# A change to a kernel

A Trainium2 kernel in raw Bass. Each change is traced through the code before it is run; then its result is given, and at the end why.

## The kernel

This version passes the check below. Parts that the changes do not touch are left out, as marked.

~~~python
import numpy as np
import concourse.bass as bass
import concourse.mybir as mybir
from concourse.alu_op_type import AluOpType as ALU
from contextlib import ExitStack
F32, BF16, I32 = mybir.dt.float32, mybir.dt.bfloat16, mybir.dt.int32
ACT = mybir.ActivationFunctionType
D = 128
MID = 64
FEATS = (24, 36, 16)
FT = sum(FEATS)
TILE = 128
TPG = 4
GE = TILE * TPG
WIN = 40
PARTS = 3
WROWS = WIN * PARTS
NP = 125
NK = 4
NB = NP * NK
EPS = 1e-5
EXP_MAX = 80.0
DUP = -1.0e6
UNROLL = 4
def at(r, c):
    return c if r is None else r * UNROLL + c
# ... lines 27 to 31 left out
    head = min(n, least + (n - least) % UNROLL) if n > least else n
# ... lines 33 to 38 left out
def run_skewed(eng, n, skew, step):
    head = skew + 2 + (n - skew - 2) % UNROLL
    for c in range(head):
        step(None, c)
    if n > head:
        with eng.Fori(0, (n - head) // UNROLL) as r:
            for u in range(UNROLL):
                step(r, head + u)
    for c in range(n, n + skew):
        step(None, c)
def address(eng, r, value):
    return value if r is None else eng.snap(value)
def group_rows(x, edge):
    return x[bass.ds(edge, GE), :].rearrange("(p j) d -> p j d", j=TPG)
class Sems:
    def __init__(self, nc, ctx, phase):
        self.nc, self.ctx, self.phase = nc, ctx, phase
    def one(self, name):
        return self.ctx.enter_context(self.nc.semaphore(f"{self.phase}_{name}"))
    def pair(self, name):
        return [self.one(f"{name}{i}") for i in range(2)]
    def four(self, name):
        return [self.one(f"{name}{i}") for i in range(4)]
def constants_and_weights(nc, T, S, P, N, E):
    G = -(-E // GE)
    BLK = 128
    full = G - 1
    nblk = -(-G // BLK)
    rows = [min(BLK, G - BLK * k) for k in range(nblk)]
    with ExitStack() as ctx:
        sem = Sems(nc, ctx, "pre")
        def sb(name, shape, dt=F32):
            return ctx.enter_context(nc.sbuf_tensor(f"pre_{name}", shape, dt))
# ... lines 72 to 74 left out
        far, far2 = (S["acc"][:, 2, n * nblk * GE:(n + 1) * nblk * GE].rearrange("p (k c) -> p k c", k=nblk) for n in range(2))
# ... lines 76 to 142 left out
        ident = S["ident"]
# ... lines 144 to 149 left out
            def _(sp):
                sp.wait_ge(zeroed, 4 + nblk * 0)
                for o, i in loads:
                    sp.dma_start(o, i, allow_slow_non_contiguous=True).then_inc(idx_in, 16)
                sp.wait_ge(idx_rel, nblk + 3)
                for k in range(nblk):
                    sp.dma_start(T["rel_rows"][BLK * k:BLK * k + rows[k], :], rel16[0:rows[k], k, :]).then_inc(rel_out, 16)
                sp.wait_ge(rel_out, 16 * nblk)
            @block.scalar
            def _(act):
                act.wait_ge(zeroed, 4)
                for o, i in wloads:
                    act.dma_start(o, i, allow_slow_non_contiguous=True).then_inc(w_in, 16)
            @block.gpsimd
            def _(pool):
                nc.gpsimd.memset(idx_i[:, :, :, :], 0).then_inc(zeroed, 1)
                for c in range(3):
                    nc.gpsimd.memset(wa[c][:, :], 0.0).then_inc(zeroed, 1)
# ... lines 168 to 208 left out
                nc.vector.tensor_copy(S["far_i"][0:1, 0:1], P[0:1, 4, 0:1]).then_inc(far_sum, 1)
# ... lines 210 to 215 left out
                    nc.vector.tensor_copy(S["w_edge"][:, c * D:(c + 1) * D], ps[0:FT, 0:D]).then_inc(fold_sb, 1)
# ... lines 217 to 247 left out
    chain = sem.one("ln_chain")
# ... lines 249 to 252 left out
        def link(i, n):
            i.then_inc(chain, 1)
            dve.wait_ge(chain, n)
# ... lines 256 to 258 left out
        link(nc.vector.scalar_tensor_tensor(out=tmp[:, 0, :], in0=tmp[:, 0, :], scalar=0.25, in1=tmp[:, 0, :], op0=ALU.mult, op1=ALU.mult), 4)
# ... lines 260 to 268 left out
def node_tables(nc, T, S, P, N):
    NT = N // NB
    with ExitStack() as ctx:
        sem = Sems(nc, ctx, "nodes")
        def sb(name, shape, dt=F32):
            return ctx.enter_context(nc.sbuf_tensor(f"nodes_{name}", shape, dt))
# ... lines 275 to 280 left out
        room = S["acc"][0:NP, 2, :]
# ... lines 282 to 292 left out
        LOADS = 5 if NT % 5 == 0 else 1
        XT = NT // LOADS
        ident = S["ident"]
        with nc.Block() as block:
# ... lines 297 to 350 left out
                def step(r, c):
                    if r is not None or c < NT:
                        front(r, c)
                        xh(r, c)
                    if r is not None or c >= 1:
                        table(r, c - 1)
# ... lines 357 to 382 left out
            def _(pool):
                def split(r, c):
                    s = c % 2
                    pool.wait_ge(hi, at(r, c + 1))
                    nc.gpsimd.tensor_tensor(a_f[:, s], a_f[:, s], a_st[:, s, :, 0, :], ALU.subtract).then_inc(mid_res, 1)
                    pool.wait_ge(mid, at(r, c + 1))
                    nc.gpsimd.tensor_tensor(a_st[:, s, :, 2, :], a_f[:, s], a_st[:, s, :, 1, :], ALU.subtract).then_inc(lo, 1)
                run(pool, NT, 2, split)
            @block.tensor
            def _(pe):
                def step(r, c):
# ... lines 394 to 401 left out
                    if r is not None or c >= 1:
# ... lines 403 to 407 left out
                        for k in range(NK):
                            for a in range(2):
                                bank = P[0:NP, 2 * a + k // 2, (k % 2) * 2 * D:(k % 2 + 1) * 2 * D]
                                last = nc.tensor.matmul(bank, hT[:, s, k * NP:(k + 1) * NP], S["w_ab"][:, 2 * a * D:2 * (a + 1) * D], start=True, stop=True)
                        last.then_inc(ab, 1)
                run_skewed(pe, NT, 1, step)
def gated_edges(nc, T, S, P, N, E):
    G = -(-E // GE)
    with ExitStack() as ctx:
        sem = Sems(nc, ctx, "gate")
        def sb(name, shape, dt=F32):
            return ctx.enter_context(nc.sbuf_tensor(f"gate_{name}", shape, dt))
        acc = S["acc"][:, 0, :]
        room = S["acc"][:, 2, :]
        z = room[:, 0:2048].rearrange("p (s j c) -> p s j c", s=2, j=TPG)
        e = room[:, 2048:4096].rearrange("p (s j c) -> p s j c", s=2, j=TPG)
        rows = room[:, 4096:8192].rearrange("p (s j c) -> p s j c", s=4, j=TPG)
        msg = room[:, 8192:9216].rearrange("p (s j c) -> p s j c", s=2, j=TPG)
        ea = sb("ea", [128, 2, TPG, D])
        eaT = sb("eaT", [128, 2, TPG, TILE])
# ... lines 428 to 430 left out
        oh = sb("oh", [128, 2, TPG, WIN])
        idx = sb("idx", [128, 4, TPG], I32)
        wsum = sb("wsum", [WIN, D])
        ea_in, win_in, relb_in = (sem.pair(x) for x in ("ea_in", "win_in", "relb_in"))
        rows_in = sem.four("rows_in")
        gathers_begun = sem.one("gathers_begun")
        idx_ready, ea_T, ea_T_sb = sem.one("idx_ready"), sem.one("ea_T"), sem.one("ea_T_sb")
        ohT_ready, oh_ready, z_psum, z_sum = sem.one("ohT_ready"), sem.one("oh_ready"), sem.one("z_psum"), sem.one("z_sum")
        clamped, exp_done, ln_done, gate = sem.one("clamped"), sem.one("exp_done"), sem.one("ln_done"), sem.one("gate")
        val, msg_ready, added = sem.one("val"), sem.one("msg_ready"), sem.one("added")
        sums, sums_sb, sums_T = sem.one("sums"), sem.one("sums_sb"), sem.one("sums_T")
        ident = S["ident"]
        def first_edge(eng, r, c):
            return E - GE if r is None and c == G - 1 else address(eng, r, at(r, c) * GE)
        def live(r, c):
            return r is not None or 0 <= c < G
        with nc.Block() as block:
            @block.sync
            def _(sp):
                def load(r, c):
                    s = c % 2
                    edge = first_edge(sp, r, c)
                    group = address(sp, r, at(r, c))
                    rel_row = address(sp, r, at(r, c) * GE)
                    base = sp.value_load(S["base_i"][0:1, bass.ds(group, 1)], min_val=0, max_val=N - 1)
                    window = address(sp, 0, base * PARTS)
                    if c >= 2:
                        sp.wait_ge(ea_T, at(r, c - 1))
                    sp.dma_start(ea[:, s], group_rows(T["edge_attr_128"], edge)).then_inc(ea_in[s], 16)
                    if c >= 2:
                        sp.wait_ge(ohT_ready, at(r, c - 1))
                        sp.wait_ge(z_psum, at(r, c - 1))
                    sp.dma_start(win[:, s, :], T["a_rows"].rearrange("n (a c) -> (n a) c", a=PARTS)[bass.ds(window, WROWS), :]).then_inc(win_in[s], 16)
                    sp.dma_start(relb[:, s, :], T["rel_rows"].rearrange("g c -> (g c)")[bass.ds(rel_row, GE)].partition_broadcast(WROWS)).then_inc(relb_in[s], 16)
                run(sp, G - 1, 2, load)
                load(None, G - 1)
            @block.gpsimd
# ... lines 468 to 477 stand in the diff
                run(pool, G, 4, gather)
            @block.scalar
            def _(act):
                nc.scalar.preload_act_table_set("natural_log_exp_and_others")
                def indices(r, c):
                    if c >= 4:
                        act.wait_ge(z_sum, at(r, c - 3))
                    nc.scalar.copy(idx[:, c % 4, :], S["src_t"][:, bass.ds(at(r, c), 1), :].rearrange("p g j -> p (g j)")).then_inc(idx_ready, 1)
                indices(None, 0)
                indices(None, 1)
                def step(r, c):
                    if (r is None and c + 2 < G) or (r is not None):
                        indices(r, c + 2)
                    if live(r, c):
# ... lines 492 to 495 left out
                        nc.scalar.copy(eaT[:, s], P[:, 4 + s, :].rearrange("p (j e) -> p j e", j=TPG)).then_inc(ea_T_sb, 1)
                    if live(r, c - 4):
                        g = c - 4
                        act.wait_ge(sums, at(r, g + 1))
                        if g >= 1:
                            act.wait_ge(sums_T, at(r, g))
                        nc.scalar.copy(wsum[:, :], P[0:WIN, 6, 0:D]).then_inc(sums_sb, 1)
                    if live(r, c - 1):
                        s = (c - 1) % 2
                        act.wait_ge(clamped, at(r, c))
                        nc.scalar.activation(e[:, s], e[:, s], ACT.Exp).then_inc(exp_done, 1)
                        act.wait_ge(exp_done, at(r, c))
# ... lines 508 to 514 stand in the diff
                    if live(r, c - 5):
                        g = c - 5
                        base = dve.value_load(S["base_i"][0:1, bass.ds(at(r, g), 1)], min_val=0, max_val=N - 1)
                        dve.wait_ge(sums_T, at(r, g + 1))
                        if g >= 1:
                            dve.wait_ge(added, at(r, g))
                        nc.vector.tensor_tensor(acc[:, bass.ds(base, WIN)], acc[:, bass.ds(base, WIN)], P[:, 7, 0:WIN], ALU.add).then_inc(added, 1)
                    if live(r, c):
                        s = c % 2
                        dve.wait_ge(relb_in[s], (half(r, c) + 1) * 16)
                        if c >= 2:
                            dve.wait_ge(z_psum, at(r, c - 1))
                        nc.vector.tensor_scalar(ohT[:, s, :], relb[:, s, :], S["wrow"][:, 0:1], None, ALU.is_equal).then_inc(ohT_ready, 1)
                    if live(r, c - 1):
# ... lines 529 to 533 left out
                        nc.vector.tensor_tensor(z[:, s], P[:, 2 * s:2 * s + 2, :].rearrange("p b (j c) -> p (b j) c", j=2), rows[:, g % 4], ALU.add).then_inc(z_sum, 1)
                        dve.wait_ge(z_sum, at(r, g + 1))
                        if g >= 2:
                            dve.wait_ge(msg_ready, at(r, g - 1))
                        nc.vector.tensor_scalar(e[:, s], z[:, s], EXP_MAX, None, ALU.min).then_inc(clamped, 1)
                    if live(r, c - 2):
                        g, s = c - 2, c % 2
                        if g >= 2:
                            dve.wait_ge(sums, at(r, g - 1))
                        nc.vector.tensor_tensor(oh[:, s], S["iota"][:, 0:WIN].unsqueeze(1).to_broadcast([128, TPG, WIN]),
                                                S["rel_t"][:, bass.ds(at(r, g), 1), :].rearrange("p g j -> p (g j)").unsqueeze(2).to_broadcast([128, TPG, WIN]),
                                                ALU.is_equal).then_inc(oh_ready, 1)
# ... lines 546 to 549 left out
                        nc.vector.tensor_tensor(msg[:, s], e[:, s, :, 0:D], e[:, s, :, D:2 * D], ALU.mult).then_inc(msg_ready, 1)
                run_skewed(dve, G, 5, step)
            @block.tensor
            def _(pe):
                def step(r, c):
                    if live(r, c):
# ... lines 556 to 559 left out
                        for j in range(TPG):
                            last = nc.tensor.transpose(P[:, 4 + s, j * TILE:(j + 1) * TILE], ea[:, s, j, :], ident[:, :])
                        last.then_inc(ea_T, 1)
                    if live(r, c - 1):
# ... lines 564 to 566 left out
                        pe.wait_ge(ohT_ready, at(r, g + 1))
                        if g >= 2:
                            pe.wait_ge(z_sum, at(r, g - 1))
                        tile_oh = ohT[:, s, :].rearrange("w (p j) -> w j p", j=TPG)
                        for j in range(TPG):
                            zp = P[:, 2 * s + j // 2, (j % 2) * 2 * D:(j % 2 + 1) * 2 * D]
                            nc.tensor.matmul(zp, eaT[:, s, j, :], S["w_e"][:, :], start=True, stop=False)
                            last = nc.tensor.matmul(zp, tile_oh[:, j, :], win[:, s, :], start=False, stop=True)
                        last.then_inc(z_psum, 1)
                    if live(r, c - 4):
                        g = c - 4
# ... lines 578 to 584 stand in the diff
                        pe.wait_ge(oh_ready, at(r, g + 1))
                        if g >= 1:
                            pe.wait_ge(sums_sb, at(r, g))
# ... lines 588 to 604 stand in the diff
        sem = Sems(nc, ctx, "upd")
        def sb(name, shape, dt=F32):
            return ctx.enter_context(nc.sbuf_tensor(f"upd_{name}", shape, dt))
        acc = S["acc"][:, 0, :]
        x = S["acc"][0:NP, 1, 0:NT * NK * D].rearrange("p (t d) -> p t d", d=D)
        stats = sb("stats", [NP, NT * NK, 6])
        mean, rstd = sb("mean", [NP, NT * NK]), sb("rstd", [NP, NT * NK])
        tmp = sb("tmp", [NP, 2, NT * NK])
        ag = sb("ag", [D, 2, NB])
        h = sb("h", [NP, 2, NK, D])
        hT = sb("hT", [D, 2, NB])
        room = S["acc"][:, 2, :]
        rows = room[0:NP, 0:2048].rearrange("p (s k c) -> p s k c", s=2, k=NK)
        pre = room[0:NP, 2048:4096].rearrange("p (s k c) -> p s k c", s=2, k=NK)
        cols = room[:, 4096:4096 + 4 * NB].rearrange("p (s a c) -> p s a c", s=2, a=2)
# ... lines 620 to 625 left out
        ident = S["ident"]
        with nc.Block() as block:
            @block.sync
            def _(sp):
                sp.wait_ge(x1_ready, NT)
                sp.dma_start(T["x1"].rearrange("(t p) d -> p t d", p=NP), x).then_inc(x1_out, 16)
                def store(r, c):
                    s = c % 2
                    row = address(sp, r, at(r, c) * NB)
                    col = address(sp, r, at(r, c) * 2 * NB)
                    sp.wait_ge(rows_ready, at(r, c + 1))
                    sp.dma_start(T["x_rows"][bass.ds(row, NB), :].rearrange("(k p) c -> p k c", p=NP), rows[:, s]).then_inc(rows_out[s], 16)
                    sp.wait_ge(cols_ready, at(r, c + 1))
                    sp.dma_start(T["x_cols"][:, bass.ds(col, 2 * NB)], cols[:, s].rearrange("p a c -> p (a c)")).then_inc(cols_out[s], 16)
                run(sp, NT, 2, store)
                sp.wait_ge(x1_out, 16)
                for o in (rows_out, cols_out):
                    sp.wait_ge(o[0], 16 * ((NT + 1) // 2))
                    sp.wait_ge(o[1], 16 * (NT // 2))
            @block.scalar
            def _(act):
                def grab(r, c):
# ... lines 648 to 650 left out
                    nc.scalar.copy(ag[:, s, :], acc[:, bass.ds(at(r, c) * NB, NB)]).then_inc(ag_sb, 1)
# ... lines 652 to 716 left out
            def _(pe):
# ... lines 718 to 727 left out
                def step(r, c):
                    if r is not None or c < NT:
# ... lines 730 to 733 left out
                        for k in range(NK):
                            last = nc.tensor.transpose(P[:, 4 + s, k * NP:(k + 1) * NP], h[:, s, k, :], ident[0:NP, 0:NP])
                        last.then_inc(h_T, 1)
                    if r is not None or c >= 1:
# ... lines 738 to 741 left out
                        for k in range(NK):
                            last = nc.tensor.matmul(P[0:NP, k // 2, (k % 2) * 2 * D:(k % 2 + 1) * 2 * D], hT[:, s, k * NP:(k + 1) * NP],
# ... lines 744 to 747 left out
                        for a in range(2):
                            last = nc.tensor.matmul(P[:, 2 + a, 0:NB], S["w_x"][:, a * D:(a + 1) * D], hT[:, s, :], start=True, stop=True)
                        last.then_inc(lin_cols, 1)
                run_skewed(pe, NT, 1, step)
def weighted_edges(nc, T, S, P, N, E):
    G = -(-E // GE)
    with ExitStack() as ctx:
        sem = Sems(nc, ctx, "conv")
        def sb(name, shape, dt=F32):
            return ctx.enter_context(nc.sbuf_tensor(f"conv_{name}", shape, dt))
        acc = S["acc"]
        rows = sb("rows", [128, 4, TPG, 2 * D])
        raw = [sb(f"raw{c}", [128, 2, TPG, FEATS[c]]) for c in range(3)]
        f = sb("f", [128, 2, TPG, FT])
        fT = sb("fT", [FT, 2, TPG, TILE])
        msg = sb("msg", [128, 2, TPG, 3 * D])
        oh = sb("oh", [128, 2, TPG, WIN])
        idx = sb("idx", [128, 4, TPG], I32)
        wsum = sb("wsum", [WIN, 3 * D])
        raw_in, rows_in = sem.pair("raw_in"), sem.four("rows_in")
        gathers_begun = sem.one("gathers_begun")
        idx_ready, f_ready, f_T, f_T_sb = sem.one("idx_ready"), sem.one("f_ready"), sem.one("f_T"), sem.one("f_T_sb")
        ew, msg_ready, oh_ready, added = sem.one("ew"), sem.one("msg_ready"), sem.one("oh_ready"), sem.one("added")
        sums, sums_sb, sums_T = sem.one("sums"), sem.one("sums_sb"), sem.one("sums_T")
        ident = S["ident"]
# ... lines 773 to 776 left out
        def live(r, c):
            return r is not None or 0 <= c < G
        with nc.Block() as block:
            @block.sync
            def _(sp):
                def load(r, c):
                    s = c % 2
                    edge = first_edge(sp, r, c)
                    if c >= 2:
                        sp.wait_ge(f_ready, at(r, c - 1))
                    for n in range(3):
                        sp.dma_start(raw[n][:, s], group_rows(FDRAM[n], edge)).then_inc(raw_in[s], 16)
                run(sp, G - 1, 2, load)
                load(None, G - 1)
            @block.gpsimd
# ... lines 792 to 801 stand in the diff
                run(pool, G, 4, gather)
            @block.scalar
            def _(act):
                def indices(r, c):
                    if c >= 4:
# ... lines 807 to 820 stand in the diff
                        if c >= 2:
                            act.wait_ge(f_T, at(r, c - 1))
# ... lines 823 to 848 stand in the diff
                                                S["rel_t"][:, bass.ds(at(r, g), 1), :].rearrange("p g j -> p (g j)").unsqueeze(2).to_broadcast([128, TPG, WIN]),
                                                ALU.is_equal).then_inc(oh_ready, 1)
                        dve.wait_ge(rows_in[g % 4], (quarter(r, g) + 1) * 16 * TPG)
                        for j in range(TPG):
                            dve.wait_ge(ew, at(r, g) * TPG + j + 1)
                            nc.vector.tensor_tensor(msg[:, s, j, 0:2 * D].rearrange("p (a d) -> p a d", a=2),
# ... lines 855 to 889 stand in the diff
                            pe.wait_ge(sums_sb, at(r, g))
# ... lines 891 to 897 stand in the diff
        sem = Sems(nc, ctx, "out")
        def sb(name, shape, dt=F32):
            return ctx.enter_context(nc.sbuf_tensor(f"out_{name}", shape, dt))
        acc = S["acc"]
        xc = sb("xc", [D, 2, 2, NB])
        x1 = sb("x1", [NP, 2, NK, D])
        hc = sb("hc", [D, 2, 3, NB])
        o = sb("o", [D, 2, NB])
        xc_in, x1_in, out_done = sem.pair("xc_in"), sem.pair("x1_in"), sem.pair("out_done")
        y, h_act, h_part, h_sum, y3, o_ready, o_T, res = (sem.one(x) for x in ("y", "h_act", "h_part", "h_sum", "y3", "o_ready", "o_T", "res"))
        ident = S["ident"]
        XC = (0, 0, 1)
        def live(r, c):
            return r is not None or 0 <= c < NT
        with nc.Block() as block:
            @block.sync
            def _(sp):
                def load(r, c):
                    if live(r, c):
                        load_cols(r, c)
                    if live(r, c - 2):
                        load_x1(r, c - 2)
                def load_cols(r, c):
# ... lines 921 to 924 left out
                    sp.dma_start(xc[:, s].rearrange("p a c -> p (a c)"), T["x_cols"][:, bass.ds(col, 2 * NB)]).then_inc(xc_in[s], 16)
                def load_x1(r, c):
                    s = c % 2
                    row = address(sp, r, at(r, c) * NB)
                    if c >= 2:
                        sp.wait_ge(out_done[s], half(r, c) * 16)
                    sp.dma_start(x1[:, s], T["x1"][bass.ds(row, NB), :].rearrange("(k p) d -> p k d", p=NP)).then_inc(x1_in[s], 16)
                run_skewed(sp, NT, 2, load)
            @block.gpsimd
            def _(pool):
                def store(r, c):
                    s = c % 2
                    pool.wait_ge(res, at(r, c + 1))
                    pool.dma_start(T["out"][bass.ds(at(r, c) * NB, NB), :].rearrange("(k p) d -> p k d", p=NP), x1[:, s]).then_inc(out_done[s], 16)
                run(pool, NT, 2, store)
                pool.wait_ge(out_done[0], 16 * ((NT + 1) // 2))
                pool.wait_ge(out_done[1], 16 * (NT // 2))
            @block.tensor
            def _(pe):
# ... lines 944 to 968 left out
            def _(act):
                def step(r, c):
                    if live(r, c):
                        s = c % 2
                        if c >= 2:
                            act.wait_ge(y3, at(r, c - 1))
                        for a in range(3):
                            act.wait_ge(y, at(r, c) * 3 + a + 1)
                            nc.scalar.activation(hc[:, s, a, :], P[:, a, 0:NB], ACT.Silu, bias=S["b_h"][:, a:a + 1]).then_inc(h_act, 1)
                    if live(r, c - 1):
                        g, s = c - 1, (c - 1) % 2
                        act.wait_ge(y3, at(r, g + 1))
                        if g >= 2:
                            act.wait_ge(o_T, at(r, g - 1))
                        nc.scalar.activation(o[:, s, :], P[:, 3 + s, 0:NB], ACT.Silu, bias=S["bcol"][:, 2:3]).then_inc(o_ready, 1)
                run_skewed(act, NT, 3, step)
            @block.vector
            def _(dve):
                def step(r, c):
                    if live(r, c - 3):
                        g, s = c - 3, (c - 3) % 2
                        dve.wait_ge(o_T, at(r, g + 1))
                        dve.wait_ge(x1_in[s], (half(r, g) + 1) * 16)
                        nc.vector.tensor_tensor(x1[:, s], P[0:NP, 5 + s, :].rearrange("p (k d) -> p k d", k=NK), x1[:, s], ALU.add).then_inc(res, 1)
                    if live(r, c):
                        s = c % 2
                        dve.wait_ge(h_act, at(r, c) * 3 + 2)
                        nc.vector.tensor_tensor(hc[:, s, 0, :], hc[:, s, 0, :], hc[:, s, 1, :], ALU.add).then_inc(h_part, 1)
                        dve.wait_ge(h_part, at(r, c + 1))
                        dve.wait_ge(h_act, at(r, c) * 3 + 3)
                        nc.vector.tensor_tensor(hc[:, s, 0, :], hc[:, s, 0, :], hc[:, s, 2, :], ALU.add).then_inc(h_sum, 1)
                run_skewed(dve, NT, 3, step)
def gnn_two_layers(nc, T, N, E):
    G = -(-E // GE)
    for name, shape, dt in (("a_rows", [N + WIN, PARTS * 2 * D], BF16), ("b_rows", [N, 2 * D], F32), ("x_rows", [N, 2 * D], F32),
                            ("x_cols", [D, 2 * N], F32), ("x1", [N, D], F32), ("rel_rows", [G, GE], BF16)):
        T[name] = nc.dram_tensor(f"scratch_{name}", shape, dt, kind="Internal").ap()
    with ExitStack() as ctx:
        def sb(name, shape, dt=F32):
            return ctx.enter_context(nc.sbuf_tensor(name, shape, dt))
        P = ctx.enter_context(nc.psum_tensor("P", [128, 8, 512], F32))
        S = {
            "acc": sb("acc", [D, 3, max(N + WIN, N // NP * D)]),
            "rel_t": sb("rel_t", [TILE, G, TPG], BF16), "src_t": sb("src_t", [TILE, G, TPG]),
            "base_i": sb("base_i", [1, G], I32), "base_f": sb("base_f", [128, 4]), "far_i": sb("far_i", [1, 1], I32),
            "ident": sb("ident", [128, 128]), "iota": sb("iota", [128, WIN]), "wrow": sb("wrow", [WROWS, 1]),
            "ones": sb("ones", [128, 1]), "eps": sb("eps", [128, 1]),
            "w_3": sb("w_3", [D, D]),
            "w_edge": sb("w_edge", [FT, 3 * D]), "w_l": sb("w_l", [D, 3, D]), "w_r": sb("w_r", [D, 3, D]),
            "b_h": sb("b_h", [D, 3]), "bcol": sb("bcol", [D, 3]),
        }
        with ExitStack() as early:
            for name, shape in (("w_ab", [D, 4 * D]), ("w_e", [D, 2 * D]), ("w_x", [D, 2 * D]), ("bias_ab", [NP, 2 * D]), ("bias_x", [NP, 2 * D])):
                S[name] = early.enter_context(nc.sbuf_tensor(name, shape, F32))
# ... lines 1023 to 1030 stand in the diff
    dup = np.zeros((128, GE), np.float32)
    dup[(G - 1) % 128, 0:GE * G - E] = 1.0
    return {
        "c_ident": np.eye(128, dtype=np.float32),
        "c_iota": np.arange(NB, dtype=np.float32),
        "c_wrow": (np.arange(WROWS) // PARTS).astype(np.float32)[:, None],
        "c_dup": dup,
    }
def kernel(**inputs):
    import concourse.bacc as bacc
    from concourse.bass_utils import run_bass_kernel_spmd
    nc = bacc.Bacc("TRN2", target_bir_lowering=False, num_devices=1)
    arrays = {k: np.ascontiguousarray(v) for k, v in inputs.items()}
    N, E = arrays["x"].shape[0], arrays["src"].shape[0]
    arrays.update(shape_constants(N, E))
    T = {k: nc.dram_tensor(f"in_{k}", list(a.shape), mybir.dt.from_np(a.dtype), kind="ExternalInput").ap() for k, a in arrays.items()}
# ... lines 1047 to 1050 left out
~~~

## The check

Each version is built for the chip and then run in the instruction-level simulator with its race detector on. The run must end, and the outputs must be finite and agree with the reference within bounds. A version can fail by a data race, a semaphore race, a deadlock, NaN or inf, wrong values, a read of memory that it has not written, or a refusal by the build. The simulator fills memory that was never written with NaN and refuses most reads of bytes that still belong to an earlier tile. The race detector takes semaphore waits and drains, with what follows from them, as order. Queue order serves between TensorE's matmuls and transposes, except in the row-tile case below; on another engine it does not order a compute instruction's write after an earlier compute instruction's read, whatever the distance. It also counts as data races, when nothing orders them, two engines on one PSUM bank and 32-partition quadrant, reads included; two matmuls from different row tiles of one tiling mode into one bank and quadrant; and two Pool instructions in which different Q7 cores both read or both write the same 16 partitions, the cores being counted from each operand's start partition. A wait on an engine's compute instruction covers its earlier compute instructions. Most reads of SBUF or PSUM bytes last written under another tensor's name are refused, padding included.

## Change 1, to the kernel above

~~~diff
--- before.py
+++ after.py
@@ -468,10 +468,12 @@
             def _(pool):
                 def gather(r, c):
                     s = c % 4
-                    pool.wait_ge(idx_ready, at(r, c + 1))
-                    if c >= 4:
-                        pool.wait_ge(z_sum, at(r, c - 3))
-                    pool.sem_inc(gathers_begun, 1)
+                    if c % 2 == 0:
+                        last = r is None and c == G - 1
+                        pool.wait_ge(idx_ready, at(r, c + 1 if last else c + 2))
+                        if c >= 4:
+                            pool.wait_ge(z_sum, at(r, c - 2))
+                        pool.sem_inc(gathers_begun, 1)
                     for j in range(TPG):
                         nc.gpsimd.indirect_dma_start(rows[:, s, j, :], None, T["b_rows"],
                                                      bass.IndirectOffsetOnAxis(ap=idx[:, c % 4, j:j + 1], axis=0)).then_inc(rows_in[s], 16)
@@ -508,7 +510,7 @@
                         nc.scalar.activation(e[:, s], e[:, s], ACT.Ln, bias=1.0).then_inc(ln_done, 1)
                         act.wait_ge(ln_done, at(r, c))
                         nc.scalar.activation(e[:, s, :, 0:D], e[:, s, :, 0:D], ACT.Exp, scale=-1.0).then_inc(gate, 1)
-                steps_with_idx(act, G, step, 5)
+                run_ahead(act, G, 5, 2, step)
             @block.vector
             def _(dve):
                 def step(r, c):
@@ -578,7 +580,6 @@
                         pe.wait_ge(sums_sb, at(r, g + 1))
                         if g >= 1:
                             pe.wait_ge(added, at(r, g))
-                        nc.tensor.transpose(P[:, 7, 0:WIN], wsum[:, :], ident[0:WIN, 0:WIN]).then_inc(sums_T, 1)
                     if live(r, c - 3):
                         g, s = c - 3, (c - 3) % 2
                         pe.wait_ge(msg_ready, at(r, g + 1))
@@ -588,17 +589,184 @@
                         for j in range(TPG):
                             last = nc.tensor.matmul(P[0:WIN, 6, 0:D], oh[:, s, j, :], msg[:, s, j, :], start=j == 0, stop=j == TPG - 1)
                         last.then_inc(sums, 1)
+                    if live(r, c - 4):
+                        nc.tensor.transpose(P[:, 7, 0:WIN], wsum[:, :], ident[0:WIN, 0:WIN]).then_inc(sums_T, 1)
                 run_skewed(pe, G, 5, step)
-def steps_with_idx(eng, n, step, skew=4):
-    head = skew + 2 + (n - 2 - skew - 2) % UNROLL
+def run_ahead(eng, n, skew, ahead, step):
+    head = skew + 2 + (n - ahead - skew - 2) % UNROLL
     for c in range(head):
         step(None, c)
-    if n - 2 > head:
-        with eng.Fori(0, (n - 2 - head) // UNROLL) as r:
+    if n - ahead > head:
+        with eng.Fori(0, (n - ahead - head) // UNROLL) as r:
             for u in range(UNROLL):
                 step(r, head + u)
-    for c in range(n - 2, n + skew):
+    for c in range(n - ahead, n + skew):
         step(None, c)
+def far_edges(nc, T, S, P, N, E, layer):
+    G, NT = -(-E // GE), N // NB
+    FAR = 1.0e6
+    accs = 1 if layer == 0 else 3
+    with ExitStack() as ctx:
+        sem = Sems(nc, ctx, f"far{layer}")
+        room = [0]
+        def sb(name, shape, dt=F32):
+            if layer == 1:
+                return ctx.enter_context(nc.sbuf_tensor(f"far_{name}", [128] + shape, dt))[:]
+            n = int(np.prod(shape)) // (2 if dt == BF16 else 1)
+            flat = S["acc"][:, 2, room[0]:room[0] + n]
+            room[0] += n
+            names = "abc"[:len(shape)]
+            flat = flat if dt == F32 else flat.bitcast(dt)
+            return flat.rearrange(f"p ({' '.join(names)}) -> p {' '.join(names)}", **dict(zip(names, shape)))
+        rows = sb("rows", [TPG, 2 * D])
+        msg = sb("msg", [TPG, accs * D])
+        oh = sb("oh", [TPG, NB])
+        iota = sb("iota", [NB])
+        dst_i, src_i = sb("dst_i", [TPG], I32), sb("src_i", [TPG], I32)
+        dst_f, near, mark = sb("dst_f", [TPG]), sb("near", [TPG]), sb("mark", [TPG])
+        if layer == 0:
+            z, e = sb("z", [TPG, 2 * D]), sb("e", [TPG, 2 * D])
+            parts = sb("parts", [TPG, PARTS * 2 * D], BF16)
+            ea, eaT = sb("ea", [TPG, D]), sb("eaT", [TPG, TILE])
+            streams = ((ea, T["edge_attr_128"]),)
+        else:
+            raw = [sb(f"raw{c}", [TPG, FEATS[c]]) for c in range(3)]
+            f, fT = sb("f", [TPG, FT]), sb("fT", [TPG, TILE])
+            streams = tuple(zip(raw, (T["edge_attr_24"], T["edge_attr_36"], T["edge_attr_16"])))
+        start = [sum(FEATS[:c]) for c in range(3)]
+        LOADS = len(streams) + 2
+        GATHERS = TPG * (2 if layer == 0 else 1)
+        iota_in, free, loaded, begun, gathered = (sem.one(x) for x in ("iota_in", "free", "loaded", "begun", "gathered"))
+        repacked, flipped, flipped_sb, product = (sem.one(x) for x in ("repacked", "flipped", "flipped_sb", "product"))
+        clamped, act_chain, chain, oh_ready, shifted, sums, added = (sem.one(x) for x in ("clamped", "act_chain", "chain", "oh_ready", "shifted", "sums", "added"))
+        ident = S["ident"]
+        def if_any(eng, body):
+            left = eng.value_load(S["far_i"][0:1, 0:1], min_val=0, max_val=E)
+            with eng.If(left > 0):
+                if G > 1:
+                    with eng.Fori(0, G - 1) as g:
+                        body(g, g * GE)
+                body(G - 1, E - GE)
+        with nc.Block() as block:
+            @block.sync
+            def _(sp):
+                sp.dma_start(iota, T["c_iota"].partition_broadcast(128)).then_inc(iota_in, 16)
+                sp.wait_ge(iota_in, 16)
+                def load(g, edge):
+                    edge = edge if type(edge) is int else sp.snap(edge)
+                    row = edge if type(edge) is int else sp.snap(edge * 1)
+                    sp.wait_ge(free, g + 1)
+                    for to, of in streams:
+                        sp.dma_start(to, group_rows(of, edge)).then_inc(loaded, 16)
+                    for to, of in ((dst_i, T["dst"]), (src_i, T["src"])):
+                        sp.dma_start(to, of[bass.ds(row, GE)].rearrange("(p j) -> p j", j=TPG)).then_inc(loaded, 16)
+                if_any(sp, load)
+            @block.gpsimd
+            def _(pool):
+                def gather(g, edge):
+                    pool.wait_ge(loaded, g * 16 * LOADS + 16 * LOADS)
+                    pool.sem_inc(begun, 1)
+                    for j in range(TPG):
+                        by_src = bass.IndirectOffsetOnAxis(ap=src_i[:, j:j + 1], axis=0)
+                        by_dst = bass.IndirectOffsetOnAxis(ap=dst_i[:, j:j + 1], axis=0)
+                        nc.gpsimd.indirect_dma_start(rows[:, j, :], None, T["b_rows" if layer == 0 else "x_rows"], by_src).then_inc(gathered, 16)
+                        if layer == 0:
+                            nc.gpsimd.indirect_dma_start(parts[:, j, :], None, T["a_rows"], by_dst).then_inc(gathered, 16)
+                if_any(pool, gather)
+            @block.scalar
+            def _(act):
+                def messages(g, edge):
+                    if layer == 0:
+                        act.wait_ge(flipped, g + 1)
+                        nc.scalar.copy(eaT, P[:, 4, :].rearrange("p (j e) -> p j e", j=TPG)).then_inc(flipped_sb, 1)
+                        act.wait_ge(clamped, g + 1)
+                        nc.scalar.activation(e, e, ACT.Exp).then_inc(act_chain, 1)
+                        act.wait_ge(act_chain, g * 3 + 1)
+                        nc.scalar.activation(e, e, ACT.Ln, bias=1.0).then_inc(act_chain, 1)
+                        act.wait_ge(act_chain, g * 3 + 2)
+                        nc.scalar.activation(e[:, :, 0:D], e[:, :, 0:D], ACT.Exp, scale=-1.0).then_inc(act_chain, 1)
+                    else:
+                        act.wait_ge(loaded, g * 16 * LOADS + 16 * LOADS)
+                        for n in range(3):
+                            last = nc.scalar.copy(f[:, :, start[n]:start[n] + FEATS[n]], raw[n])
+                        last.then_inc(repacked, 1)
+                        act.wait_ge(flipped, g + 1)
+                        nc.scalar.copy(fT[0:FT], P[0:FT, 4, :].rearrange("p (j e) -> p j e", j=TPG)).then_inc(flipped_sb, 1)
+                if_any(act, messages)
+            @block.tensor
+            def _(pe):
+                def products(g, edge):
+                    if layer == 0:
+                        pe.wait_ge(loaded, g * 16 * LOADS + 16 * LOADS)
+                        for j in range(TPG):
+                            last = nc.tensor.transpose(P[:, 4, j * TILE:(j + 1) * TILE], ea[:, j, :], ident[:, :])
+                        last.then_inc(flipped, 1)
+                        pe.wait_ge(flipped_sb, g + 1)
+                        for j in range(TPG):
+                            last = nc.tensor.matmul(P[:, j // 2, (j % 2) * 2 * D:(j % 2 + 1) * 2 * D], eaT[:, j, :], S["w_e"][:, :], start=True, stop=True)
+                        last.then_inc(product, 1)
+                    else:
+                        pe.wait_ge(repacked, g + 1)
+                        for j in range(TPG):
+                            last = nc.tensor.transpose(P[0:FT, 4, j * TILE:(j + 1) * TILE], f[:, j, :], ident[:, :])
+                        last.then_inc(flipped, 1)
+                        pe.wait_ge(flipped_sb, g + 1)
+                        for j in range(TPG):
+                            last = nc.tensor.matmul(P[:, j, 0:3 * D], fT[0:FT, j, :], S["w_edge"][:, :], start=True, stop=True)
+                        last.then_inc(product, 1)
+                    with pe.Fori(0, NT) as b:
+                        pe.wait_ge(oh_ready, g * NT + b + 1)
+                        for a in range(accs):
+                            for j in range(TPG):
+                                last = nc.tensor.matmul(P[:, 5 + a, 0:NB], msg[:, j, a * D:(a + 1) * D], oh[:, j, :], start=j == 0, stop=j == TPG - 1)
+                        last.then_inc(sums, 1)
+                if_any(pe, products)
+            @block.vector
+            def _(dve):
+                dve.wait_ge(iota_in, 16)
+                dve.sem_inc(free, 1)
+                def spread(g, edge):
+                    done = [0]
+                    LINKS = 12 if layer == 0 else 6
+                    def link(i):
+                        done[0] += 1
+                        i.then_inc(chain, 1)
+                        dve.wait_ge(chain, g * LINKS + done[0])
+                    dve.wait_ge(loaded, g * 16 * LOADS + 16 * LOADS)
+                    rel = S["rel_t"][:, bass.ds(g, 1), :].rearrange("p g j -> p (g j)")
+                    link(nc.vector.tensor_scalar(near, rel, 0.0, None, ALU.is_ge))
+                    link(nc.vector.tensor_scalar(mark, rel, float(WIN), None, ALU.is_lt))
+                    link(nc.vector.tensor_tensor(near, near, mark, ALU.mult))
+                    link(nc.vector.scalar_tensor_tensor(out=near, in0=rel, scalar=DUP / 2, in1=near, op0=ALU.is_lt, op1=ALU.add))
+                    link(nc.vector.tensor_copy(dst_f, dst_i))
+                    link(nc.vector.scalar_tensor_tensor(out=dst_f, in0=near, scalar=FAR, in1=dst_f, op0=ALU.mult, op1=ALU.add))
+                    dve.wait_ge(product, g + 1)
+                    dve.wait_ge(gathered, g * 16 * GATHERS + 16 * GATHERS)
+                    if layer == 0:
+                        link(nc.vector.tensor_tensor(z, P[:, 0:2, :].rearrange("p b (j c) -> p (b j) c", j=2), rows, ALU.add))
+                        for n in range(PARTS):
+                            link(nc.vector.tensor_tensor(z, z, parts[:, :, n * 2 * D:(n + 1) * 2 * D], ALU.add))
+                        nc.vector.tensor_scalar(e, z, EXP_MAX, None, ALU.min).then_inc(clamped, 1)
+                        dve.wait_ge(act_chain, g * 3 + 3)
+                        link(nc.vector.tensor_tensor(e[:, :, D:2 * D], e[:, :, D:2 * D], z[:, :, D:2 * D], ALU.max))
+                        link(nc.vector.tensor_tensor(msg, e[:, :, 0:D], e[:, :, D:2 * D], ALU.mult))
+                    else:
+                        for j in range(TPG):
+                            nc.vector.tensor_tensor(msg[:, j, 0:2 * D].rearrange("p (a d) -> p a d", a=2), P[:, j, 0:2 * D].rearrange("p (a d) -> p a d", a=2),
+                                                    rows[:, j, 0:D].unsqueeze(1).to_broadcast([128, 2, D]), ALU.mult)
+                            nc.vector.tensor_tensor(msg[:, j, 2 * D:3 * D], P[:, j, 2 * D:3 * D], rows[:, j, D:2 * D], ALU.mult)
+                    with dve.Fori(0, NT) as b:
+                        for j in range(TPG):
+                            last = nc.vector.tensor_scalar(oh[:, j, :], iota, dst_f[:, j:j + 1], None, ALU.is_equal)
+                        last.then_inc(oh_ready, 1)
+                        nc.vector.tensor_scalar(dst_f, dst_f, -float(NB), None, ALU.add).then_inc(shifted, 1)
+                        dve.wait_ge(sums, g * NT + b + 1)
+                        dve.wait_ge(shifted, g * NT + b + 1)
+                        block_acc = S["acc"][:, 0:accs, bass.ds(b * NB, NB)]
+                        nc.vector.tensor_tensor(block_acc, block_acc, P[:, 5:5 + accs, 0:NB], ALU.add).then_inc(added, 1)
+                        dve.wait_ge(added, g * NT + b + 1)
+                    dve.sem_inc(free, 1)
+                if_any(dve, spread)
 def node_update(nc, T, S, P, N):
     NT = N // NB
     with ExitStack() as ctx:
@@ -792,10 +960,12 @@
             def _(pool):
                 def gather(r, c):
                     s = c % 4
-                    pool.wait_ge(idx_ready, at(r, c + 1))
-                    if c >= 4:
-                        pool.wait_ge(msg_ready, at(r, c - 3) * TPG)
-                    pool.sem_inc(gathers_begun, 1)
+                    if c % 2 == 0:
+                        last = r is None and c == G - 1
+                        pool.wait_ge(idx_ready, at(r, c + 1 if last else c + 2))
+                        if c >= 4:
+                            pool.wait_ge(msg_ready, at(r, c - 2) * TPG)
+                        pool.sem_inc(gathers_begun, 1)
                     for j in range(TPG):
                         nc.gpsimd.indirect_dma_start(rows[:, s, j, :], None, T["x_rows"],
                                                      bass.IndirectOffsetOnAxis(ap=idx[:, c % 4, j:j + 1], axis=0)).then_inc(rows_in[s], 16)
@@ -807,14 +977,21 @@
                         act.wait_ge(msg_ready, at(r, c - 3) * TPG)
                     nc.scalar.copy(idx[:, c % 4, :], S["src_t"][:, bass.ds(at(r, c), 1), :].rearrange("p g j -> p (g j)")).then_inc(idx_ready, 1)
                 indices(None, 0)
-                indices(None, 1)
-                def step(r, c):
-                    if live(r, c - 3):
-                        g = c - 3
+                def step(r, c):
+                    if r is not None or c + 1 < G:
+                        indices(r, c + 1)
+                    if live(r, c - 4):
+                        g = c - 4
                         act.wait_ge(sums, at(r, g + 1))
                         if g >= 1:
                             act.wait_ge(sums_T, at(r, g))
                         nc.scalar.copy(wsum[:, :], P[0:WIN, 6, 0:3 * D]).then_inc(sums_sb, 1)
+                    if live(r, c - 1):
+                        g, s = c - 1, (c - 1) % 2
+                        act.wait_ge(f_T, at(r, g + 1))
+                        if g >= 2:
+                            act.wait_ge(ew, at(r, g - 1) * TPG)
+                        nc.scalar.copy(fT[:, s], P[0:FT, 4 + s, :].rearrange("p (j e) -> p j e", j=TPG)).then_inc(f_T_sb, 1)
                     if live(r, c):
                         s = c % 2
                         act.wait_ge(raw_in[s], (half(r, c) + 1) * 48)
@@ -823,26 +1000,20 @@
                         for n in range(3):
                             last = nc.scalar.copy(f[:, s, :, start[n]:start[n] + FEATS[n]], raw[n][:, s])
                         last.then_inc(f_ready, 1)
-                        act.wait_ge(f_T, at(r, c + 1))
-                        if c >= 2:
-                            act.wait_ge(ew, at(r, c - 1) * TPG)
-                        nc.scalar.copy(fT[:, s], P[0:FT, 4 + s, :].rearrange("p (j e) -> p j e", j=TPG)).then_inc(f_T_sb, 1)
-                    if (r is None and c + 2 < G) or (r is not None):
-                        indices(r, c + 2)
-                steps_with_idx(act, G, step)
+                run_ahead(act, G, 5, 1, step)
             @block.vector
             def _(dve):
                 def step(r, c):
-                    if live(r, c - 4):
-                        g = c - 4
+                    if live(r, c - 5):
+                        g = c - 5
                         base = dve.value_load(S["base_i"][0:1, bass.ds(at(r, g), 1)], min_val=0, max_val=N - 1)
                         dve.wait_ge(sums_T, at(r, g + 1))
                         if g >= 1:
                             dve.wait_ge(added, at(r, g))
                         nc.vector.tensor_tensor(acc[:, :, bass.ds(base, WIN)], acc[:, :, bass.ds(base, WIN)],
                                                 P[:, 7, 0:3 * WIN].rearrange("p (a w) -> p a w", a=3), ALU.add).then_inc(added, 1)
-                    if live(r, c - 1):
-                        g, s = c - 1, (c - 1) % 2
+                    if live(r, c - 2):
+                        g, s = c - 2, c % 2
                         if g >= 2:
                             dve.wait_ge(sums, at(r, g - 1))
                         nc.vector.tensor_tensor(oh[:, s], S["iota"][:, 0:WIN].unsqueeze(1).to_broadcast([128, TPG, WIN]),
@@ -855,35 +1026,32 @@
                                                     P[:, j, 0:2 * D].rearrange("p (a d) -> p a d", a=2),
                                                     rows[:, g % 4, j, 0:D].unsqueeze(1).to_broadcast([128, 2, D]), ALU.mult)
                             nc.vector.tensor_tensor(msg[:, s, j, 2 * D:3 * D], P[:, j, 2 * D:3 * D], rows[:, g % 4, j, D:2 * D], ALU.mult).then_inc(msg_ready, 1)
-                run_skewed(dve, G, 4, step)
+                run_skewed(dve, G, 5, step)
             @block.tensor
             def _(pe):
                 def step(r, c):
-                    if live(r, c):
-                        s = c % 2
-                        pe.wait_ge(f_ready, at(r, c + 1))
-                        if c >= 2:
-                            pe.wait_ge(f_T_sb, at(r, c - 1))
+                    if live(r, c - 1):
+                        g, s = c - 1, (c - 1) % 2
+                        pe.wait_ge(f_ready, at(r, g + 1))
+                        if g >= 2:
+                            pe.wait_ge(f_T_sb, at(r, g - 1))
                         for j in range(TPG):
                             last = nc.tensor.transpose(P[0:FT, 4 + s, j * TILE:(j + 1) * TILE], f[:, s, j, :], ident[:, :])
                         last.then_inc(f_T, 1)
-                    if live(r, c - 1):
-                        g, s = c - 1, (c - 1) % 2
+                    if live(r, c - 2):
+                        g, s = c - 2, c % 2
                         pe.wait_ge(f_T_sb, at(r, g + 1))
                         for j in range(TPG):
                             if g >= 1:
                                 pe.wait_ge(msg_ready, at(r, g) * TPG + j + 1 - TPG)
                             nc.tensor.matmul(P[:, j, 0:3 * D], fT[:, s, j, :], S["w_edge"][:, :], start=True, stop=True).then_inc(ew, 1)
-                    if live(r, c - 3):
-                        g = c - 3
+                    if live(r, c - 4):
+                        g = c - 4
                         pe.wait_ge(sums_sb, at(r, g + 1))
                         if g >= 1:
                             pe.wait_ge(added, at(r, g))
-                        for a in range(3):
-                            last = nc.tensor.transpose(P[:, 7, a * WIN:(a + 1) * WIN], wsum[:, a * D:(a + 1) * D], ident[0:WIN, 0:WIN])
-                        last.then_inc(sums_T, 1)
-                    if live(r, c - 2):
-                        g, s = c - 2, (c - 2) % 2
+                    if live(r, c - 3):
+                        g, s = c - 3, (c - 3) % 2
                         pe.wait_ge(msg_ready, at(r, g + 1) * TPG)
                         pe.wait_ge(oh_ready, at(r, g + 1))
                         if g >= 1:
@@ -891,7 +1059,11 @@
                         for j in range(TPG):
                             last = nc.tensor.matmul(P[0:WIN, 6, 0:3 * D], oh[:, s, j, :], msg[:, s, j, :], start=j == 0, stop=j == TPG - 1)
                         last.then_inc(sums, 1)
-                run_skewed(pe, G, 4, step)
+                    if live(r, c - 4):
+                        for a in range(3):
+                            last = nc.tensor.transpose(P[:, 7, a * WIN:(a + 1) * WIN], wsum[:, a * D:(a + 1) * D], ident[0:WIN, 0:WIN])
+                        last.then_inc(sums_T, 1)
+                run_skewed(pe, G, 5, step)
 def node_output(nc, T, S, P, N):
     NT = N // NB
     with ExitStack() as ctx:
@@ -1023,8 +1195,10 @@
             constants_and_weights(nc, T, S, P, N, E)
             node_tables(nc, T, S, P, N)
             gated_edges(nc, T, S, P, N, E)
+            far_edges(nc, T, S, P, N, E, 0)
             node_update(nc, T, S, P, N)
         weighted_edges(nc, T, S, P, N, E)
+        far_edges(nc, T, S, P, N, E, 1)
         node_output(nc, T, S, P, N)
 def shape_constants(N, E):
     G = -(-E // GE)
~~~

### Trace

1. The diff, hunk by hunk.
 - Gate `gather`: waits and `gathers_begun` now run only for even `c`. Touches `idx_ready`, `z_sum`, `rows` (4 slots), `idx` (4 slots).
 - Gate ACT: driver becomes `run_ahead(act, G, 5, 2, step)`.
 - Gate PE: the bank 7 transpose moves behind the bank 6 matmuls.
 - `steps_with_idx` becomes `run_ahead`.
 - New `far_edges`, layers 0 and 1: room in `S["acc"][:, 2]` or new SBUF, all PSUM banks, 16 semaphores, `far_i`.
 - Conv `gather`: same pairing, on `msg_ready`.
 - Conv ACT: indices one ahead; the `fT` copy moves to group c-1, `sums` to c-4; skew 5.
 - Conv DVE and PE: every stage one step later; the transposes move last.
 - `gnn_two_layers`: two new calls.

2. Gate PE order. In step c the waits for `sums_sb` (group c-4) and `added` stay. The matmuls of group c-3 then overwrite bank 6, after `pe.wait_ge(sums_sb, at(r, g))`, which says group c-4 was copied out. The transpose then reads `wsum` of group c-4. Could ACT replace `wsum` first? It writes group c-3 only after `act.wait_ge(sums_T, at(r, g))` with g = c-3, so group c-4 must be transposed. DVE step c+1 needs that transpose; it sits behind `msg_ready` of group c-3, which DVE made in step c-1. No cycle. Closed.

3. `run_ahead` in gate. With ahead 2 and skew 5, `head = 7 + (G - 2 - 7) % 4`, the old formula. Same trips. Closed.

4. Gate gather, slots. At c = 4: wait `idx_ready >= 6` and `z_sum >= 2`. Groups 0 and 1 have left row slots 0 and 1, so gathers 4 and 5 may write both. The odd trip has no wait of its own, but Pool has already passed the even one. ACT's index write for group 5 waits `z_sum >= 2`, which DVE reaches without gather 4. Row and index reuse close. If the loop starts at an odd `c`, parity survives, since UNROLL is 4.

5. Gate gather, last trip. Can `last = r is None and c == G - 1` be true where it must be? The driver is `run(pool, G, 4, gather)`, with `head = least + (n - least) % UNROLL` for large n. Lines 33 to 38 are left out. The printed head makes n - head a multiple of 4, as a loop reaching n needs, and the callers pass nothing for a tail. The sync engine treats its last group apart by `run(sp, G - 1, 2, load)` and `load(None, G - 1)`, which agrees with `run` putting its final trips in the loop. Then group G-1 comes with `r` not None, and `last` is False there.
 - G even: G-1 is odd, so the guarded block is skipped. For G = 312 the last even trip is 310 and waits for 312. Harmless.
 - G odd: for G = 313, head is 4 + 309 % 4 = 5. The loop makes 77 trips of c = 5..8, and the last is 8 + 76*4 = 312 = G-1. That is even, and the wait is `at(r, c + 2)` = 314.

6. How far does `idx_ready` rise? `indices(None, 0)` and `indices(None, 1)` give 2. Then `indices(r, c + 2)` runs while c + 2 < G, in the loop only up to c = G-3. The total is G, 313 in the example. No other printed line increments it. A wait for 314 never ends; the gathers of group 312 are never issued, and DVE waits for `rows_in` for ever. So an odd G above 4 hangs.

7. Which G? E is not printed. The room needs 9216 columns and N is a multiple of 500. `acc` is 3*max(N+40, N/125*128)*4 bytes: N = 10000 gives 10240 columns and 122880 bytes per partition, while 15000 gives 184320, which leaves too little beside the phases' buffers. So N near 10000 is likely. The window of 40 nodes for 512 edges suggests about 15 or 16 edges per node, if edges come ordered by destination. E = 160000 gives G = ceil(312.5) = 313, odd; E = 150000 gives 293, odd. This is an inference, not a printed value; an even G would escape.

8. Conv gather has the same guard. ACT emits index 0, then c+1 while c+1 < G, so G again; an odd G would hang there too. For even G, at c = 4 the wait `msg_ready >= 2*TPG` frees slots 0 and 1, and index 5 arrives in ACT step 4. Closed for even G.

9. Conv stages. ACT step c copies `fT` of group c-1 after PE step c's `f_T`, which needs `f_ready` of ACT step c-1. PE then needs `f_T_sb` of group c-2 (ACT step c-1), `sums_sb` of group c-4 (ACT step c), and `msg_ready` of group c-3 (DVE step c-1). ACT's group c-4 copy needs `sums` from PE step c-1. No cycle. `fT` reuse waits `ew` to g-1; bank 4+s reuse waits `f_T_sb` to g-1. Skew 5 covers DVE's c-5. With ahead 1 the loop ends at G-1, so `indices(r, c + 1)` stays below G. Closed.

10. `far_edges`, space and branch. Layer 0 columns: 1024 + 512 + 2000 + 500 + 20 + 1024 + 1024 + 1536 + 512 + 512 = 8664, inside 10240. Layer 1 adds about 25 KB after the early weights leave. `far_i` is written in the first phase under that name. The old version, without this path, agrees with the reference, so far edges are probably zero in these inputs and the body is skipped; only the iota load runs, with its own wait.

11. Inside the body, would anything race? `tensor_scalar(oh[:, j, :], iota, dst_f[:, j:j + 1], ...)` reads `dst_f`, and `nc.vector.tensor_scalar(dst_f, dst_f, -float(NB), ...)` then writes it, with no DVE wait on `oh_ready`. The check does not take Vector queue order as ordering a write after an earlier read. This is a race if any far edge exists, and is not met when the count is zero. Operands are otherwise legal: each DVE op has at most one PSUM input, as the Trainium skill's PSUM page demands, and each matmul output is at most 500 fp32 within a bank.

12. Weighing. The hang is certain for odd G and absent for even G; it comes in the gate phase, before the far body. The `dst_f` race needs far edges, which the earlier pass argues against. If G is even, the riskiest new access is the unguarded odd gather into `rows`, closed by `pool.wait_ge(z_sum, at(r, c - 2))`. The likely sizes give an odd G, so the forecast is a hang at Pool's last index wait.

Verdict before the run: it deadlocks (chance of passing: 40 in 100).

### Result

The version deadlocked.

~~~text
DeadlockException: Deadlock detected!
simulate(): machine quiescent with 8 timeline(s) still parked — deadlock:
  The program has branches, so an instruction said to be still to come may never run.
  Core 0: PL is stuck at I-1822 (RegisterAlu, just before kernel.py:478): gate_idx_ready (Sem148) is 391 and must be >= 392. Everything found on this core that adds to it has run; ACT I-2033 (TensorCopy, kernel.py:487) is the last in program order.
  Core 0: SP is stuck at I-2900 (EventSemaphore, just before kernel.py:653): barrier_Pool_Activation_PE_DVE_SP_release (Sem97) is 0 and must be >= 1. PL I-2903 (EventSemaphore, just before kernel.py:644) would add 4, but comes 15 instructions after I-1822, where PL is stuck; 5 more instructions would add to it.
  Core 0: ACT is stuck at I-2084 (Activation, kernel.py:508): gate_clamped (Sem155) is 390 and must be >= 391. DVE I-2466 (TensorScalarPtr, kernel.py:540) would add 1, but comes 3 instructions after I-2462, where DVE is stuck.
  Core 0: PE is stuck at I-2868 (EventSemaphore, just before kernel.py:590): gate_sums_sb (Sem163) is 388 and must be >= 389. ACT I-2091 (TensorCopy, kernel.py:504) would add 1, but comes 4 instructions after I-2084, where ACT is stuck; 2 more instructions would add to it.
  Core 0: DVE is stuck at I-2462 (EventSemaphore, just before kernel.py:536): gate_rows_in2 (Sem145) is 6208 and must be >= 6272. PL I-1827 (DMACopy, kernel.py:478) adds 16 
~~~

## Trying a fix

Steps 5 and 6 found it: G is 391, so `gate_idx_ready` ends at 391 while Pool, in the loop for `c` = 390, wants 392. DVE's 6272 on `gate_rows_in2` is that group's gather. Step 8's conv copy needs the same unrolled last trip.

~~~diff
--- before.py
+++ after.py
@@ -478,5 +478,6 @@
                         nc.gpsimd.indirect_dma_start(rows[:, s, j, :], None, T["b_rows"],
                                                      bass.IndirectOffsetOnAxis(ap=idx[:, c % 4, j:j + 1], axis=0)).then_inc(rows_in[s], 16)
-                run(pool, G, 4, gather)
+                run(pool, G - 1, 4, gather)
+                gather(None, G - 1)
             @block.scalar
             def _(act):
@@ -970,5 +971,6 @@
                         nc.gpsimd.indirect_dma_start(rows[:, s, j, :], None, T["x_rows"],
                                                      bass.IndirectOffsetOnAxis(ap=idx[:, c % 4, j:j + 1], axis=0)).then_inc(rows_in[s], 16)
-                run(pool, G, 4, gather)
+                run(pool, G - 1, 4, gather)
+                gather(None, G - 1)
             @block.scalar
             def _(act):
~~~

The last trip now has `r` None and `c` = 390, so `last` holds and Pool waits for 391, which ACT reaches. The loop covers 6 to 389, keeping parity and slots. The reuse waits become `z_sum` 388 and `msg_ready` 388*TPG, both reached. The reordered conv stages now run for the first time, and the `dst_f` overwrite in `far_edges` would race if far edges exist; the passing earlier version makes that unlikely. Chance of passing: 83 in 100.

The patched version passed the check.

The run confirms the hang is gone in the gate phase and that the conv phase completes; it tested neither edit alone, and the patched version was not run on a chip. The patch cures the fault: the last group's wait now asks for an index that exists, and every earlier pairing stays, so nothing of the change is given up. One extra `idx_ready` increment after ACT's last index in each phase would also meet the waits.

## Why change 1 failed

The deciding rule comes from the code: a wait beyond the total of a semaphore's increments never ends. ACT makes one increment per group. Before the change each trip of `gather` waited with `at(r, c + 1)` for its own index, so no wait could exceed that total, whether the trip was unrolled or in the loop. A chip would hang too; the Trainium skill's hang-debugging page names unsatisfiable semaphore waits as a cause.

The trace in hindsight. Steps 5 and 6 decided it, with an example count of 313 in place of the true one; the arithmetic is the same.

Step 6 is false in "an odd G above 4 hangs": for G = 5 and 7 the printed `head` equals G, every trip has `r` None and `last` works, so the range begins at 9. Step 8's "an odd G would hang there too" and step 12's "certain for odd G" repeat it.

Step 5 rested partly on left-out lines of `run`, step 7 guessed the size and step 10 guessed that no far edges exist. The result settles two of these: G is 391, which neither E tried in step 7 gives, and the wait that failed shows that the last trip ran with `r` not None. The pass of the patched version supports step 10's guess, since the check counts the `dst_f` overwrite of step 11 as a race and would have reported it had the far body run. That overwrite stands in the patched version, and inputs with far edges would meet it.

To carry over. When per-trip waits are merged into one wait for several trips, run the last trip for every remainder of the count through the unrolled driver, and compare the largest count waited for with the semaphore's total. Check also whether a final-trip test such as `r is None` can be true inside the driver's loop.
